# A change to a kernel

A Trainium2 kernel in raw Bass. Each change is traced through the code before it is run; then its result is given, and at the end why.

## The inputs

From the reference program:

~~~python
kernel_name = 'mk_audio_tower_d2_tok_audfeat512_r4_c8bde2'
~~~

The reference program's inputs, by name, type and shape:

~~~text
x: float32 [16, 750, 64]
L0_tok_W: float32 [128, 320]
L0_tok_b: float32 [128]
L0_tok_gamma: float32 [128]
L0_tok_beta: float32 [128]
L0_attn_Wg: float32 [384, 128]
L0_attn_bg: float32 [384]
L0_attn_Wlr: float32 [1, 128]
L0_attn_blr: float32 [1]
L0_attn_Wo: float32 [128, 128]
L0_attn_bo: float32 [128]
L0_ffn_gate_weight: float32 [128, 16]
L0_ffn_w1: float32 [16, 128, 128]
L0_ffn_b1: float32 [16, 128]
L0_ffn_w2: float32 [16, 128, 128]
L0_ffn_b2: float32 [16, 128]
L1_attn_video_embeds: float32 [64, 12, 128]
L1_attn_ln1_g: float32 [128]
L1_attn_ln1_b: float32 [128]
L1_attn_Wq: float32 [128, 128]
L1_attn_bq: float32 [128]
L1_attn_Wk: float32 [128, 128]
L1_attn_bk: float32 [128]
L1_attn_Wv: float32 [128, 128]
L1_attn_bv: float32 [128]
L1_attn_Wo: float32 [128, 128]
L1_attn_bo: float32 [128]
L1_attn_Wl: float32 [128, 128]
L1_attn_bl: float32 [128]
L1_attn_ln2_g: float32 [128]
L1_attn_ln2_b: float32 [128]
L1_attn_ln3_g: float32 [128]
L1_attn_ln3_b: float32 [128]
L1_ffn_gate_w: float32 [128, 8]
L1_ffn_gate_b: float32 [8]
L1_ffn_w1: float32 [8, 128, 256]
L1_ffn_b1: float32 [8, 256]
L1_ffn_w2: float32 [8, 256, 128]
L1_ffn_b2: float32 [8, 128]
~~~

## The kernel

This version passes the check below. Parts that the changes do not touch are left out, as marked.

~~~python
from contextlib import ExitStack
import numpy as np
import concourse.bass as bass
from concourse import mybir
ALU = mybir.AluOpType
ACT = mybir.ActivationFunctionType
F32 = mybir.dt.float32
BF16 = mybir.dt.bfloat16
AX_X = mybir.AxisListType.X
P = 128
B = 16
T_IN = 750
CTX = 5
T = T_IN - CTX + 1
C = 128
NC = 6
LAST = T - (NC - 1) * P
TP = NC * P
NCH = B * NC
PAIRS = B // 2
HALF_T = T // 2
EVEN = ((0, HALF_T + 1), (HALF_T + 1, HALF_T - 1))
GC = 3
GW = GC * P
# ... lines 25 to 29 left out
E1 = 8
NV = 64
FR = 12
NFREE = (384, T - 384)
EPS = 1e-5
def rows(c):
    return P if c < NC - 1 else LAST
class Ctx:
    pass
def phase_scope(nc, k):
# ... lines 40 to 42 left out
    def sb(name, shape, dt=F32):
        return stack.enter_context(nc.sbuf_tensor(name, shape, dt))
    def sem(name):
        taken.append(stack.enter_context(nc.semaphore(name)))
        return taken[-1]
# ... lines 48 to 52 left out
def conv_phase(nc, k):
    stack, sb, sem = phase_scope(nc, k)
    with stack:
# ... lines 56 to 58 left out
        RING = 3
        xh, xl = sb("c_xh", [P, RING, T_IN], F32R), sb("c_xl", [P, RING, T_IN], F32R)
# ... lines 61 to 68 left out
        conv_ps, conv_relu, stats = sem("conv_ps"), sem("conv_relu"), sem("conv_stats")
# ... lines 70 to 74 left out
        with nc.Block() as block:
# ... lines 76 to 124 left out
            def _(act):
# ... lines 126 to 139 left out
                for b in range(B):
                    if b + 2 < B:
                        high(b + 2)
                    for half in range(2):
                        act.wait_ge(conv_ps, 2 * b + half + 1)
                        at, wide = EVEN[half]
                        nc.scalar.activation(yT[:, b, at:at + wide], k.ps[:, b % 2 * 2 + half, 0:wide], ACT.Relu,
                                             bias=k.conv_b[:, 0:1]).then_inc(conv_relu, 1)
# ... lines 148 to 185 left out
        with nc.Block() as block:
# ... lines 187 to 190 left out
            def _(pool):
                for b in range(B):
                    pool.wait_ge(tr_ps, b + 1)
                    nc.gpsimd.tensor_scalar(yn[:, b % 2, 0:T], yT[:, b, :], bsc[:, 2:3], bsc[:, 3:4],
                                            ALU.mult, ALU.add).then_inc(yn_ready, 1)
            @block.vector
            def _(dve):
                def stats(b):
# ... lines 199 to 205 left out
                dve.wait_ge(counted, B)
            @block.tensor
            def _(pe):
                pe.sem_inc(tr_ps, 2)
# ... lines 210 to 219 left out
            def _(act):
                act.sem_inc(h_stored, 2)
                act.wait_ge(pads, 1)
                with act.Fori(0, PAIRS) as i:
                    for par in range(2):
# ... lines 225 to 229 left out
                        nc.scalar.activation(k.h[0:LAST, b, NC - 1, :],
                                             k.psf[0:LAST, o + 5 * P:o + 6 * P], ACT.Copy).then_inc(h_stored, 1)
def norm_phase(nc, k, tag, twice=False, shift=False):
    stack, sb, sem = phase_scope(nc, k)
    with stack:
# ... lines 235 to 239 left out
        with nc.Block() as block:
# ... lines 241 to 273 left out
            def _(act):
                act.wait_ge(chain, chain0 + 7)
                nc.scalar.activation(tmp[:, 2, :], tmp[:, 1, :], ACT.Sqrt, bias=k.eps[:, 0:1]).then_inc(rooted, 1)
                if twice:
                    act.wait_ge(chain, chain0 + 10)
                    nc.scalar.activation(tmp[:, 2, :], tmp[:, 3, :], ACT.Sqrt, bias=k.eps[:, 0:1]).then_inc(rooted, 1)
def over_pairs(eng, body):
# ... lines 281 to 286 stand in the diff
        self.xl = sb(tag + "xl", [P, 4, GC, P])
        self.xT = sb(tag + "xT", [P, 2, TP])
        self.normed, self.turned, self.moved = sem(tag + "normed"), sem(tag + "turned"), sem(tag + "moved")
    def norm(self, i, g, src):
        for j in range(GC):
            c = (g % 2) * GC + j
            at = i * (2 * NC) + ((g // 2) * NC + c)
# ... lines 294 to 313 left out
    def move(self, act, i, g, bank, scale=None, bias=None):
# ... lines 315 to 324 left out
def delta_phase(nc, k):
    stack, sb, sem = phase_scope(nc, k)
    with stack:
        BS = 16
        BIG = 2 * BS
# ... lines 330 to 332 left out
        xl = sb("d_xl", [P, 4, GC, P])
        yb = sb("yb", [P, 4, GC, P])
        xT = sb("d_xT", [P, 2, 2, TP])
# ... lines 336 to 379 left out
        def bc(row, n, w=P):
            return row[:, None, :].to_broadcast([P, n, w])
        def seq(t, par):
            return t[:, par * NC:(par + 1) * NC]
# ... lines 384 to 394 left out
        with nc.Block() as block:
            @block.vector
            def _(dve):
                def norm(i, g):
                    for j in range(GC):
                        c = (g % 2) * GC + j
                        at = i * (2 * NC) + ((g // 2) * NC + c)
# ... lines 402 to 469 left out
                def stats(i, par):
                    dve.wait_ge(h_ready, i * 4 + (2 * par + 2 + 4))
                    for c in range(NC):
                        at = i * (2 * NC) + (par * NC + c)
# ... lines 474 to 478 left out
                def body(i, p, before_last, last_pair):
                    q = 1 - p
                    more = not (before_last or last_pair)
                    for c in range(NC):
                        for par in range(2):
                            if c:
                                dve.wait_ge(r_ps, i * UP + ((c - 1) * 2 + par + 1))
                                nc.vector.tensor_tensor(R[:, par, :], kvl[:, p, par * NC + c, C:2 * C],
                                                        k.ps[:, par * 4, 0:P], ALU.subtract).then_inc(r_ready, 1)
                        for par in range(2):
                            dve.wait_ge(u_ps, i * 12 + (c * 2 + par + 1))
                            nc.vector.tensor_scalar(UU[:, par, P:2 * P], k.ps[:, par * 4, 0:P],
                                                    kvl[:, p, par * NC + c, 2 * C:2 * C + 1], None, ALU.mult)
                            nc.vector.tensor_copy(UU[:, par, 0:P], k.ps[:, par * 4, 0:P]).then_inc(u_ready, 1)
                        if c == 1 and not last_pair:
                            for par in range(2):
                                gram(i + 1, par)
                        if c in (3, 4) and more:
                            for g in (2 * c - 6, 2 * c - 5):
                                dve.wait_ge(turned, i * 4 + (g + 5))
                                norm(i + 2, g)
                    for par in range(2):
                        dve.wait_ge(m_ps, i * 2 + (par + 1))
                        nc.vector.tensor_tensor(bb[:, par, :], k.ps[:, par * 4, 0:P], k.bo0[:, :],
                                                ALU.add).then_inc(bb_ready, 1)
                    dve.wait_ge(bb_ready, i * 2 + 2)
                    for g in range(4):
                        par = g // 2
                        dve.wait_ge(y_ps, i * 4 + (g + 1))
                        dve.wait_ge(h_ready, i * 4 + (g + 1))
                        nc.vector.tensor_tensor(yb[:, g], k.ps[:, par * 4 + g % 2, 0:GW].rearrange("p (c t) -> p c t", t=P),
                                                bc(bb[:, par, :], GC), ALU.add).then_inc(yb_ready, 1)
                    if more:
                        part(i + 2, p, range(12))
                    if not last_pair:
                        levels(i + 1, False, p if more else None)
# ... lines 515 to 532 left out
            def _(pool):
# ... lines 534 to 545 left out
                def added(i):
# ... lines 547 to 559 left out
            def _(sp):
# ... lines 561 to 564 left out
                for i in range(PAIRS - 2):
# ... lines 566 to 568 left out
                    for b in range(P // BIG):
                        at = slice(b * BIG, (b + 1) * BIG)
# ... lines 571 to 584 left out
                    for b in range(P // BIG):
                        at = slice(b * BIG, (b + 1) * BIG)
                        sp.dma_start(D[at, :, at], k.blocks[1, b].rearrange("m j i -> j m i")).then_inc(db_out, 16)
            @block.scalar
            def _(act):
# ... lines 590 to 617 left out
                def body(i, p, before_last, last_pair):
                    q = 1 - p
                    for c in range(NC):
                        if c == 0 and not last_pair:
                            keys(i + 1, q)
                        for par in range(2):
                            act.wait_ge(sk_ps, i * 12 + (c * 2 + par + 1))
                            if c < NC - 1:
                                nc.scalar.activation(S[:, par, :], k.ps[:, par * 4 + 1, 0:P], ACT.Copy).then_inc(s_ready, 1)
                            else:
                                nc.scalar.activation(kvs[:, par, :], k.ps[:, par * 4 + 1, P:2 * P],
                                                     ACT.Copy).then_inc(kvs_ready, 1)
                        if c == 0 and not last_pair:
                            for par in range(2):
                                unit(par)
                    for par in range(2):
                        act.wait_ge(pt_ps, i * 2 + (par + 1))
                        nc.scalar.activation(PT[:, par, :], k.ps[:, par * 4, 0:P + 1], ACT.Copy).then_inc(pt_ready, 1)
                    for par in range(2):
                        act.wait_ge(m_ps, i * 2 + (par + 1))
                        nc.scalar.activation(M[:, par, :], k.ps[:, par * 4 + 1, 0:P], ACT.Copy).then_inc(m_ready, 1)
                    if not (before_last or last_pair):
                        keys_in(i + 2, p)
                    if not last_pair:
                        levels(i + 1)
# ... lines 643 to 654 left out
            def _(pe):
                def front(i, q, kind, x):
# ... lines 657 to 731 left out
                def body(i, p, before_last, last_pair):
# ... lines 733 to 790 left out
class ExpertOrder:
    TILES = 2 * E0 * CAP // P
    BATCHES = 6
    LEAD = 4
# ... lines 795 to 817 left out
    def parts(self, tile):
# ... lines 819 to 829 left out
    def front(self):
# ... lines 831 to 840 left out
    def units(self):
        out = []
        pieces, front = self.pieces(), self.front()
        N = len(pieces)
        ends = [lo + tile * P < E0 * CAP * (par + 1) == hi + tile * P for tile, par, lo, hi in pieces]
        parts = [2.5 if ends[(m + self.LEAD) % N] else 1 for m in range(N)]
        shares = [int(len(front) * sum(parts[:m]) / sum(parts)) for m in range(N)] + [len(front)]
        for at in range(self.LEAD - N, PAIRS * N):
# ... lines 849 to 872 left out
def expert_choice_phase(nc, k):
    stack, sb, sem = phase_scope(nc, k)
    with stack:
        F32R = mybir.dt.float32r
        HB = B // 2
        order = ExpertOrder()
        units = order.units()
        TILES = order.TILES
        HT = TILES * PAIRS // 2
# ... lines 882 to 905 left out
        gates = sb("gates", [P, 2 * HT])
# ... lines 907 to 912 left out
        lg_ps, lg_free, chain, expd = (sem(x) for x in ("lg_ps", "lg_free", "sm_chain", "sm_exp"))
# ... lines 914 to 918 left out
        t_ps, t_moved, hid_ps, hid_ready, o_ps, o_ready = (
# ... lines 920 to 933 left out
        with nc.Block() as block:
# ... lines 935 to 958 left out
            def _(dve):
                for i in range(HP):
                    for g in range(4):
# ... lines 962 to 964 left out
                        for j in range(GC):
                            at = chunk(i, g, j)
# ... lines 967 to 1013 left out
                for p, kind, x in units:
# ... lines 1015 to 1034 left out
                    elif kind == "added":
# ... lines 1036 to 1039 left out
                        if s == 0:
                            hh = k.h[:, b, 0:GC, :]
                            nc.vector.tensor_tensor(hh, hh, bank, ALU.add).then_inc(h_added, 1)
                        else:
                            hh = k.h[:, b, GC:NC - 1, :]
                            nc.vector.tensor_tensor(hh, hh, bank[:, 0:GC - 1, :], ALU.add)
                            hh = k.h[0:LAST, b, NC - 1, :]
# ... lines 1047 to 1080 left out
            def _(act):
                def normed(i, g):
                    act.wait_ge(nt.turned, (i - 1) * 4 + (g + 1))
                    act.wait_ge(kept[g], i * 16 * (1 + g % 2))
                    for j in range(GC):
                        at = chunk(i, g, j)
                        last = nc.scalar.activation(nt.xl[:, g, j, :], k.h[:, at // NC, at % NC, :], ACT.Identity,
                                                    bias=k.mean[:, at:at + 1], scale=k.rstd[:, at:at + 1])
                    last.then_inc(nt.normed, 1)
                def logits(i):
# ... lines 1091 to 1094 left out
                def exponent(hf):
                    act.wait_ge(chain, 5 * hf + 2)
                    part = z[:, hf * HCH:(hf + 1) * HCH, :]
                    nc.scalar.activation(part, part, ACT.Exp).then_inc(expd, 1)
# ... lines 1099 to 1272 left out
def video_phase(nc, k):
    stack, sb, sem = phase_scope(nc, k)
    with stack:
# ... lines 1276 to 1282 left out
        stats, rooted, chain, normed = sem("v_stats"), sem("v_root"), sem("v_chain"), sem("v_normed")
        vt_ps, vt_ready, k_ps, v_ps, laid, vd_ready = (
            sem(x) for x in ("vt_ps", "vt_ready", "vk_ps", "vv_ps", "v_laid", "vd_ready"))
        with nc.Block() as block:
# ... lines 1287 to 1318 left out
            def _(act):
# ... lines 1320 to 1322 left out
                nc.scalar.activation(vT[:, :], k.psf[:, 0:NC * P], ACT.Identity, scale=k.g1[:, 0:1],
                                     bias=k.b1n[:, 0:1]).then_inc(vt_ready, 1)
# ... lines 1325 to 1340 left out
def attention_phase(nc, k):
    stack, sb, sem = phase_scope(nc, k)
    with stack:
# ... lines 1344 to 1357 left out
        tree, summed, rd_ready, w_ready, a_ps, a_ready, o_ps, o_ready = (
            sem(x) for x in ("tree", "summed", "rd_ready", "aw_ready", "a_ps", "a_ready", "ao_ps", "ao_ready"))
        logged = sem("logged")
        ST = 2 * NC
# ... lines 1362 to 1379 left out
        with nc.Block() as block:
# ... lines 1381 to 1417 left out
            def _(act):
                def norm(i, g):
                    for j in range(GC):
                        c = (g % 2) * GC + j
                        at = i * ST + (g // 2) * NC + c
# ... lines 1423 to 1471 left out
            def _(pool):
                for n in range(NCH):
                    e, m = eb[:, n % 4], wide(n)
                    if n >= 2:
                        pool.wait_ge(summed, n - 1)
                    for s in range(3):
                        pool.wait_ge(e_ready, 3 * n + s + 1)
                        v = s * FB
                        nc.gpsimd.tensor_tensor(t1[:, n % 2, 0:m, 2 * s:2 * s + 2].rearrange("p t v -> p v t"),
                                                e[:, v:v + 2, 0:m], e[:, v + 2:v + 4, 0:m], ALU.add).then_inc(tree, 1)
            @block.tensor
            def _(pe):
# ... lines 1484 to 1492 left out
                for n in range(NCH + 5):
                    a = n - 4
                    logits, values = n < NCH, 0 <= a < NCH
# ... lines 1496 to 1536 left out
                    if 0 <= o < NCH:
# ... lines 1538 to 1540 left out
                        elif before:
                            pe.wait_ge(q_ready, before[0] * 4 + before[1] + 1)
                        elif o:
                            pe.wait_ge(o_ready, o)
                        nc.tensor.matmul(k.ps[:, 7, 0:P], ones[:, :], bo3[:, :], start=True, stop=False)
                        nc.tensor.matmul(k.ps[:, 7, 0:P], aT[:, o % 2, :], k.wo1[:, :],
                                         start=False, stop=True).then_inc(o_ps, 1)
# ... lines 1548 to 1554 stand in the diff
    def pair(self, last_pair):
        out = []
# ... lines 1557 to 1575 stand in the diff
    def bank(self, n):
        return (n + len(self.PROLOGUE)) % 4
    def vectors(self, pieces):
        return sum(kind in self.BY_VECTOR for kind, _, _ in pieces)
    def filled(self, i, n):
        return i * len(self.steady) + (len(self.PROLOGUE) + n + 1)
    def emptied(self, i, n, by_vector, last_pair=False):
        pieces = self.PROLOGUE + self.of(last_pair)[:n + 1]
        v, steady_v = self.vectors(pieces), self.vectors(self.steady)
        if by_vector:
            return i * steady_v + v
        return i * (len(self.steady) - steady_v) + (len(pieces) - v)
    def find(self, kind, x, par, last_pair=False):
        return next(n for n, (k, y, u) in enumerate(self.of(last_pair)) if (k, y) == (kind, x) and u // E1 == par)
def tail_phase(nc, k):
    stack, sb, sem = phase_scope(nc, k)
    with stack:
        F32R = mybir.dt.float32r
        order = TailOrder()
        PRO = len(order.PROLOGUE)
# ... lines 1596 to 1604 stand in the diff
        wl1 = sb("t_wl1", [P, C])
        stats = sb("t_stats", [P, 3, NC, 6])
        nv = sb("t_nv", [P, 4, NC])
        mean, rstd = sb("t_mean", [P, 3, NC]), sb("t_rstd", [P, 3, NC])
        lg, l2, pr, oh0, oh1 = (sb("t_" + x, [P, NC, E1]) for x in ("lg", "l2", "pr", "oh0", "oh1"))
        mx, pm = sb("t_mx", [P, 2, NC]), sb("t_pm", [P, NC])
        wt = sb("t_wt", [P, 2, P])
        minus_half = sb("t_minus_half", [P, NC])
        wT = sb("t_wT", [NC * E1, P])
        full, free, freed, o_ps, added = (sem(x) for x in ("t_full", "t_free", "t_freed", "t_o_ps", "t_added"))
        w_split, wl_ready, normed_o, normed_x = (sem(x) for x in ("t_w_split", "t_wl", "t_normed_o", "t_normed_x"))
# ... lines 1616 to 1621 stand in the diff
        b2 = k.b2_1[:].rearrange("p c d -> p (c d)")
        def bc(row):
            return row[:, None, :].to_broadcast([P, GC, P])
        def seq(i, q):
            return i * 2 + q
        def nth(i, q, each, n):
            return i * (2 * each) + (q * each + n)
# ... lines 1629 to 1632 left out
        def filled(i, kind, x, q):
            return order.filled(i, piece(kind, x, q))
        def emptied(i, kind, x, q):
            n = piece(kind, x, q)
            if n < 0:
                done = order.PROLOGUE[:n + PRO + 1]
                v = order.vectors(done)
                return v if kind in order.BY_VECTOR else len(done) - v
            return order.emptied(i, n, kind in order.BY_VECTOR)
        def group(ap):
            return ap.rearrange("p (c t) -> p c t", t=P)
        def bank_of(kind, x, q):
            return order.bank(piece(kind, x, q))
        with nc.Block() as block:
# ... lines 1647 to 1657 stand in the diff
                def norm_out(i, q):
                    for c in range(NC):
                        last = nc.vector.bn_stats(stats[:, 2, c, :], k.big[:, seq(i, q), c, :])
                    last.then_inc(small, 1)
# ... lines 1662 to 1667 left out
                def linear_sum(i, q):
                    for g in range(2):
                        dve.wait_ge(full, filled(i, "lin", g, q))
                        nc.vector.tensor_tensor(ol[:, g * GC:(g + 1) * GC, :],
                                                group(k.ps[:, bank_of("lin", g, q), 0:GW]), bc(k.bl), ALU.add).then_inc(freed, 1)
                    dve.wait_ge(freed, emptied(i, "lin", 1, q))
                    for c in range(NC):
                        last = nc.vector.bn_stats(stats[:, 0, c, :], ol[:, c, :])
                    last.then_inc(small, 1)
                def variance(i, q, w, n):
                    me, ve, mo, vo = (stats[:, w, :, x] for x in (1, 2, 4, 5))
                    dve.wait_ge(small, nth(i, q, SMALL, n))
                    nc.vector.tensor_tensor(nv[:, 0, :], me, mo, ALU.add)
                    nc.vector.tensor_tensor(nv[:, 1, :], me, mo, ALU.subtract)
                    nc.vector.tensor_tensor(nv[:, 2, :], ve, vo, ALU.add).then_inc(small, 1)
                    dve.wait_ge(small, nth(i, q, SMALL, n + 1))
                    nc.vector.tensor_scalar(mean[:, w, :], nv[:, 0, :], 0.5, None, ALU.mult)
                    nc.vector.tensor_tensor(nv[:, 3, :], nv[:, 1, :], nv[:, 1, :], ALU.mult)
                    nc.vector.tensor_scalar(nv[:, 2, :], nv[:, 2, :], 1.0 / C, EPS, ALU.mult, ALU.add).then_inc(small, 1)
                    dve.wait_ge(small, nth(i, q, SMALL, n + 2))
                    nc.vector.scalar_tensor_tensor(out=nv[:, 1, :], in0=nv[:, 3, :], scalar=0.25,
                                                   in1=nv[:, 2, :], op0=ALU.mult, op1=ALU.add).then_inc(varied, 1)
                    dve.wait_ge(rooted, nth(i, q, 3, ROOT[w]))
                def norm_sum(i, q):
# ... lines 1692 to 1694 left out
                    dve.wait_ge(small, nth(i, q, SMALL, 7))
                    for c in range(NC):
                        last = nc.vector.tensor_scalar(ol[:, c, :], ol[:, c, :], rstd[:, 0, c:c + 1],
                                                       mean[:, 0, c:c + 1], ALU.mult, ALU.add)
                        if c % GC == GC - 1:
                            last.then_inc(timed, 1)
# ... lines 1701 to 1715 stand in the diff
                            last.then_inc(normed_x, 1)
                prio = k.prio[:, None, :].to_broadcast([P, NC, E1])
                def wide(a):
                    return a[:, :, None].to_broadcast([P, NC, E1])
                def rank(i, q):
                    n = [0]
                    def link(ins):
                        n[0] += 1
                        ins.then_inc(ranked, 1)
                        dve.wait_ge(ranked, nth(i, q, RANKS, n[0]))
                    dve.wait_ge(full, filled(i, "logits", 0, q))
                    nc.vector.tensor_tensor(lg[:], k.ps[:, bank_of("logits", 0, q), 0:NC * E1].rearrange("p (c e) -> p c e", e=E1),
                                            k.gate_b[:, None, :].to_broadcast([P, NC, E1]), ALU.add).then_inc(freed, 1)
                    dve.wait_ge(freed, emptied(i, "logits", 0, q))
# ... lines 1730 to 1740 left out
                def weigh(i, q):
                    n = [RANKED]
                    def link(ins):
                        n[0] += 1
                        ins.then_inc(ranked, 1)
                        dve.wait_ge(ranked, nth(i, q, RANKS, n[0]))
                    dve.wait_ge(expd, nth(i, q, 1, 1))
                    dve.wait_ge(ranked, nth(i, q, RANKS, RANKED))
                    link(nc.vector.tensor_scalar(pm[:], mx[:, 0, :], 1.0, None, ALU.add))
                    link(nc.vector.reciprocal(mx[:, 1, :], pm[:]))
                    link(nc.vector.tensor_tensor(mx[:, 0, :], mx[:, 0, :], mx[:, 1, :], ALU.mult))
                    link(nc.vector.tensor_tensor(l2[:], oh1[:], wide(mx[:, 0, :]), ALU.mult))
                    link(nc.vector.tensor_tensor(pr[:], oh0[:], wide(mx[:, 1, :]), ALU.mult))
                    link(nc.vector.tensor_tensor(wt[:, q % 2, 0:NC * E1].rearrange("p (c e) -> p c e", e=E1), l2[:], pr[:],
# ... lines 1755 to 1761 stand in the diff
                        dve.wait_ge(full, order.filled(i, n))
                        nc.vector.tensor_tensor(hh, hh, group(k.ps[:, order.bank(n), 0:GW]), ALU.add).then_inc(freed, 1)
# ... lines 1764 to 1791 stand in the diff
                            norm_tokens(i, par + 1)
                        if e == 6 and not last_pair:
                            norm_out(i, par + 2)
                        if e == 7 and front:
                            rank(i, par + 1)
                        if u:
# ... lines 1798 to 1803 stand in the diff
                linear_sum(0, 0)
                norm_sum(0, 0)
# ... lines 1806 to 1813 stand in the diff
                    pool.wait_ge(varied, nth(i, q, 3, ROOT[w]))
                    nc.gpsimd.tensor_tensor(rstd[:, w, :], nv[:, 1, :], minus_half[:], ALU.pow).then_inc(rooted, 1)
                def front(i, q, first=False):
                    if first:
                        pool.wait_ge(w_split, 1)
                        pool.wait_ge(normed_o, 2)
                        nc.gpsimd.tensor_tensor(w1l[:], k.w1_1[:], w1h[:].bitcast(F32), ALU.subtract).then_inc(w_split, 1)
                    root(i, q, 0)
                    for g in range(2):
                        t = ol[:, g * GC:(g + 1) * GC, :]
                        pool.wait_ge(timed, nth(i, q, 2, g + 1))
                        nc.gpsimd.tensor_tensor(t, t, bc(k.g3), ALU.mult).then_inc(scaled, 1)
                        pool.wait_ge(scaled, nth(i, q, 4, 2 * g + 1))
                        nc.gpsimd.tensor_tensor(t, t, bc(k.b3n), ALU.add).then_inc(scaled, 1)
                    root(i, q, 1)
# ... lines 1829 to 1835 stand in the diff
                        root(i, 2, 2)
                        front(i, 2)
                        root(i, 3, 2)
                nc.gpsimd.memset(wt[:], 0.0).then_inc(zeroed, 1)
# ... lines 1840 to 1844 left out
                over_pairs(pool, body)
            @block.scalar
            def _(act):
                def empty(i, q, kind, x, bank):
                    if kind == "turn_o":
                        nc.scalar.activation(oT[x], k.ps[:, bank, 0:GW], ACT.Identity, scale=k.g2c[:, 0:1],
# ... lines 1851 to 1857 stand in the diff
                def body(i, last_pair):
                    for n, (kind, x, u) in enumerate(order.of(last_pair)):
                        if kind in order.BY_VECTOR:
# ... lines 1861 to 1866 stand in the diff
                        if x == 0:
                            act.wait_ge(o_ps, i * U + (u + 1))
# ... lines 1869 to 1883 stand in the diff
                def room(i, n, last_pair):
                    if n >= 4:
                        by_vector = order.of(last_pair)[n - 4][0] in order.BY_VECTOR
# ... lines 1887 to 1893 stand in the diff
                        for j in range(GC):
                            last = nc.tensor.transpose(k.ps[:, bank, j * P:(j + 1) * P], ol[:, x * GC + j, :], k.ident[:, :])
                    elif kind == "lin":
                        pe.wait_ge(free, emptied(i, "turn_o", x, q))
# ... lines 1898 to 1900 left out
                    elif kind == "turn_x":
                        pe.wait_ge(normed_x, nth(i, q, 2, x + 1))
                        for j in range(GC):
                            last = nc.tensor.transpose(k.ps[:, bank, j * P:(j + 1) * P], xl[:, x, j, :], k.ident[:, :])
                    elif kind == "logits":
# ... lines 1906 to 1912 stand in the diff
                    e = u % E1
# ... lines 1914 to 1927 stand in the diff
                        bank = order.bank(n)
                        room(i, n, last_pair)
                        if kind == "hidden":
                            f, s = divmod(x, 2)
                            g, w = par * 2 + s, NFREE[s]
                            if e == 0 and f == 0:
                                pe.wait_ge(split, nth(i, par, 2, s + 1))
                            ps = k.ps[:, bank, 0:w]
                            nc.tensor.matmul(ps, w1h[:, 2 * e + f, :], xh[:, g, 0:w], start=True, stop=False)
                            nc.tensor.matmul(ps, w1h[:, 2 * e + f, :], xlo[:, g, 0:w], start=False, stop=False)
                            nc.tensor.matmul(ps, w1l[:, 2 * e + f, :], xh[:, g, 0:w],
                                             start=False, stop=True).then_inc(full, 1)
                        elif kind == "wT":
                            pe.wait_ge(ranked, nth(i, par, RANKS, RANKS))
                            nc.tensor.transpose(k.ps[:, bank, 0:P], wt[:, par, :], k.ident[:, :]).then_inc(full, 1)
                        elif kind == "bias":
# ... lines 1944 to 1949 stand in the diff
                            if u:
                                output(i, u - 1, last_pair)
                    output(i, U - 1, last_pair)
                pe.sem_inc(o_ps, 2)
                pe.wait_ge(wl_ready, 1)
                for n, (kind, x, _) in enumerate(order.PROLOGUE):
                    if n >= 4:
                        prior = order.PROLOGUE[n - 4]
# ... lines 1958 to 1964 stand in the diff
        def sb(name, shape, dt=F32):
            return ctx.enter_context(nc.sbuf_tensor(name, shape, dt))
        k.out = out
        k.xT = a["xT"]
        k.ps = ctx.enter_context(nc.psum_tensor("banks", [P, 8, 512], F32))[:]
        k.psf = k.ps.rearrange("p b n -> p (b n)")
# ... lines 1971 to 1978 left out
        k.norm_chain, k.norm_rooted = (
            ctx.enter_context(nc.semaphore(x)) for x in ("norm_chain", "norm_rooted"))
        k.norm_past = (0, 0)
        k.stale = []
        first, rest = [], []
        def load(name, shape, dram, group=rest, dt=F32):
# ... lines 1985 to 1992 left out
        def col(name, src, group=rest):
            return load(name, [P, 1], a[src].rearrange("(p a) -> p a", a=1), group)
        def row(name, src, lo=0, n=C):
# ... lines 1996 to 1999 left out
        k.ident = load("ident", [P, P], a["ident"], first)
# ... lines 2001 to 2022 left out
        k.video = load("video", [P, NC, C], a["video"].rearrange("(c p) d -> p c d", p=P))
# ... lines 2024 to 2043 left out
        k.w1_1 = load("w1_1", [P, 2 * E1, P], a["L1_ffn_w1T"])
        k.w2_1 = load("w2_1", [P, 2 * E1, C], a["L1_ffn_w2"].rearrange("e (f p) d -> p (e f) d", p=P))
        k.b1_1 = load("b1_1", [P, 2 * E1], a["L1_ffn_b1T"])
        block_diagonal = [(k.b2_1[c * E1:(c + 1) * E1, c, :], a["L1_ffn_b2"]) for c in range(NC)]
        k.first_loads, k.rest_loads = first, rest
        k.zeroed_loads = block_diagonal + [(k.gate0[:, 0:E0], a["L0_ffn_gate_weight"])]
# ... lines 2050 to 2055 stand in the diff
        delta_phase(nc, k)
        norm_phase(nc, k, "n1", shift=True)
        expert_choice_phase(nc, k)
        norm_phase(nc, k, "n2", twice=True, shift=True)
        with ExitStack() as att:
            k.big = att.enter_context(nc.sbuf_tensor("o_all", [P, B, NC, C], F32))
# ... lines 2062 to 2118 left out
~~~

## The check

Each version is built for the chip and then run in the instruction-level simulator with its race detector on. The run must end, and the outputs must be finite and agree with the reference within bounds. A version can fail by a data race, a semaphore race, a deadlock, NaN or inf, wrong values, a read of memory that it has not written, or a refusal by the build. The simulator fills memory that was never written with NaN and refuses most reads of bytes that still belong to an earlier tile.

## Change 1, to the kernel above

~~~diff
--- before.py
+++ after.py
@@ -281,6 +281,11 @@
     with eng.Fori(0, PAIRS - 1) as i:
         body(i, False)
     body(PAIRS - 1, True)
+def first_then_pairs(eng, body):
+    body(0, False, True)
+    with eng.Fori(1, PAIRS - 1) as i:
+        body(i, False, False)
+    body(PAIRS - 1, True, False)
 class NormTranspose:
     def __init__(self, nc, k, tag, sb, sem):
         self.nc, self.k = nc, k
@@ -1548,7 +1553,7 @@
 class TailOrder:
     PROLOGUE = [("turn_o", 0, 0), ("turn_o", 1, 0), ("lin", 0, 0), ("lin", 1, 0), ("turn_x", 0, 0), ("turn_x", 1, 0),
                 ("logits", 0, 0)]
-    BY_VECTOR = ("lin", "logits", "bias")
+    BY_VECTOR = ("lin", "logits", "bias", "back")
     def __init__(self):
         self.steady, self.ending = self.pair(False), self.pair(True)
         assert len(self.steady) % 4 == 0
@@ -1557,19 +1562,22 @@
         for u in range(2 * E1):
             par, e = divmod(u, E1)
             front = not (last_pair and par)
-            out += [("hidden", x, u) for x in range(4)]
+            out += [("hidden", x, u) for x in range(2)]
+            if e == 0:
+                out.append(("wT", 0, u))
+            if e == 7 and front:
+                out.append(("logits", 0, u))
+            out += [("hidden", x, u) for x in range(2, 4)]
             if e == 0 and front:
                 out += [("turn_o", g, u) for g in range(2)]
             if e == 1 and front:
                 out += [("lin", g, u) for g in range(2)]
             if e == 2:
-                out.append(("wT", 0, u))
+                out += [("back", g, u) for g in range(2)]
             if e == 3:
                 out += [("bias", g, u) for g in range(2)]
             if e in (5, 6) and front:
                 out.append(("turn_x", e - 5, u))
-            if e == 7 and front:
-                out.append(("logits", 0, u))
         return out
     def of(self, last_pair):
         return self.ending if last_pair else self.steady
@@ -1596,9 +1604,11 @@
         w1h, w1l = sb("t_w1h", [P, 2 * E1, P], F32R), sb("t_w1l", [P, 2 * E1, P], F32R)
         xh, xlo = sb("t_xh", [P, 4, GW], F32R), sb("t_xlo", [P, 4, GW], F32R)
         xl = sb("t_xl", [P, 2, GC, P])
-        xT = sb("t_xT", [P, 4, GW])
+        xT = sb("t_xT", [P, 2, GW])
         ol = sb("t_ol", [P, NC, P])
-        hx = sb("t_hx", [P, NC, P])
+        wtb = sb("t_wtb", [P, 2, NC, P])
+        sums = sb("t_sums", [P, 2, TP])
+        parts = k.video[:].rearrange("p c d -> p (c d)")
         room = [t[:].rearrange("p e f -> p (e f)") for t in (k.w1_0, k.w2_0)]
         gb = [r[:, 0:2 * TP].rearrange("p (f t) -> p f t", f=2) for r in room]
         oT = [r[:, 2 * TP:2 * TP + GW] for r in room]
@@ -1616,6 +1626,9 @@
         small, varied, rooted, timed, scaled, summed, split = (
             sem(x) for x in ("t_small", "t_varied", "t_rooted", "t_timed", "t_scaled", "t_summed", "t_split"))
         ranked, expd, zeroed, halved = sem("t_ranked"), sem("t_expd"), sem("t_zeroed"), sem("t_halved")
+        gates_out, gates_in = sem("t_gates_out"), [sem(f"t_gates_in{q}") for q in range(2)]
+        folded, final = sem("t_folded"), sem("t_final")
+        MORE = E1 - 1
         U = 2 * E1
         SMALL, RANKS, RANKED = 10, 18, 12
         ROOT = (2, 3, 1)
@@ -1647,11 +1660,27 @@
             @block.sync
             def _(sp):
                 clear_stale(sp, k)
-                for b in range(B):
-                    sp.wait_ge(added, E1 * (b + 1) + 2)
+                def store(b):
+                    sp.wait_ge(final, b + 1)
                     sp.dma_start(k.out[b, 0:T - LAST, :].rearrange("(c p) d -> p c d", p=P),
                                  k.h[:, b, 0:NC - 1, :]).then_inc(k.stored, 16)
                     sp.dma_start(k.out[b, T - LAST:T, :], k.h[0:LAST, b, NC - 1, :]).then_inc(k.stored, 16)
+                for b in range(B):
+                    i, par = divmod(b, 2)
+                    last_pair = i == PAIRS - 1
+                    gates = k.gates[b % 2]
+                    sp.wait_ge(free, order.emptied(i, order.find("wT", 0, par, last_pair), False, last_pair))
+                    sp.dma_start(gates, wT[:]).then_inc(gates_out, 16)
+                    sp.wait_ge(gates_out, 16 * (b + 2))
+                    for e in range(E1):
+                        n = b * E1 + e
+                        if n >= 2:
+                            sp.wait_ge(added, n + 1)
+                        row = gates.rearrange("(c e) t -> e c t", e=E1)[e]
+                        sp.dma_start(wtb[:, n % 2], row.partition_broadcast(P)).then_inc(gates_in[n % 2], 16)
+                        if e == 5 and b:
+                            store(b - 1)
+                store(B - 1)
                 sp.wait_ge(k.stored, 32 * B)
             @block.vector
             def _(dve):
@@ -1701,15 +1730,16 @@
                 def norm_tokens(i, q):
                     for g in range(2):
                         dve.wait_ge(scaled, nth(i, q, 4, 2 * g + 2))
-                        nc.vector.tensor_tensor(hx[:, g * GC:(g + 1) * GC, :], k.h[:, seq(i, q), g * GC:(g + 1) * GC, :],
-                                                ol[:, g * GC:(g + 1) * GC, :], ALU.add).then_inc(summed, 1)
+                        hh = k.h[:, seq(i, q), g * GC:(g + 1) * GC, :]
+                        nc.vector.tensor_tensor(hh, hh, ol[:, g * GC:(g + 1) * GC, :], ALU.add).then_inc(summed, 1)
                     dve.wait_ge(summed, nth(i, q, 2, 2))
+                    nc.vector.memset(nv[:, 3, :], 0.0)
                     for c in range(NC):
-                        last = nc.vector.bn_stats(stats[:, 1, c, :], hx[:, c, :])
+                        last = nc.vector.bn_stats(stats[:, 1, c, :], k.h[:, seq(i, q), c, :])
                     last.then_inc(small, 1)
                     variance(i, q, 1, 8)
                     for c in range(NC):
-                        last = nc.vector.tensor_scalar(xl[:, c // GC, c % GC, :], hx[:, c, :],
+                        last = nc.vector.tensor_scalar(xl[:, c // GC, c % GC, :], k.h[:, seq(i, q), c, :],
                                                        mean[:, 1, c:c + 1], rstd[:, 1, c:c + 1],
                                                        ALU.subtract, ALU.mult)
                         if c % GC == GC - 1:
@@ -1755,7 +1785,6 @@
                                                  ALU.add))
                     assert n[0] == RANKS
                 def bias(i, q, last_pair):
-                    dve.wait_ge(added, i * U + (q * E1 + 2 + 2))
                     for g in range(2):
                         hh = k.h[:, seq(i, q), g * GC:(g + 1) * GC, :]
                         n = order.find("bias", g, q, last_pair)
@@ -1764,28 +1793,55 @@
                 def gated(i, u, last_pair):
                     par, e = divmod(u, E1)
                     dve.wait_ge(o_ps, i * U + (u + 3))
+                    dve.wait_ge(gates_in[u % 2], i * (8 * U) + 16 * (u // 2 + 1))
                     if e:
-                        dve.wait_ge(added, i * U + (u + 2))
-                    if e == 2:
-                        dve.wait_ge(freed, order.emptied(i, order.find("bias", 1, par, last_pair), True, last_pair))
-                    for c in range(NC):
-                        n = rows(c)
-                        o = 2048 + (u % 2) * 1024 + c * P
-                        hh = k.h[0:n, seq(i, par), c, :]
-                        last = nc.vector.scalar_tensor_tensor(out=hh, in0=k.psf[0:n, o:o + P],
-                                                              scalar=wt[0:n, par, c * E1 + e:c * E1 + e + 1],
-                                                              in1=hh if e else hx[0:n, c, :], op0=ALU.mult, op1=ALU.add)
+                        dve.wait_ge(folded, i * (2 * MORE) + (par * MORE + e))
+                    acc = sums[:, par]
+                    gate = wtb[:, u % 2].rearrange("p c t -> p (c t)")
+                    for s in range(2):
+                        at = slice(s * GW, s * GW + NFREE[s])
+                        last = nc.vector.tensor_tensor(parts[:, at] if e else acc[:, at],
+                                                       k.ps[:, 4 + u % 2 * 2 + s, 0:NFREE[s]], gate[:, at], ALU.mult)
                     last.then_inc(added, 1)
-                def body(i, last_pair):
+                    if e:
+                        dve.wait_ge(added, i * U + (u + 3))
+                        for s in range(2):
+                            at = slice(s * GW, s * GW + NFREE[s])
+                            last = nc.vector.tensor_tensor(acc[:, at], acc[:, at], parts[:, at], ALU.add)
+                        last.then_inc(folded, 1)
+                def returned(b, i, n, last_pair, biased):
+                    dve.wait_ge(freed, biased)
+                    bank = group(k.ps[:, order.bank(n), 0:GW])
+                    dve.wait_ge(full, order.filled(i, n))
+                    hh = k.h[:, b, 0:GC, :]
+                    nc.vector.tensor_tensor(hh, hh, bank, ALU.add).then_inc(freed, 1)
+                    bank = group(k.ps[:, order.bank(n + 1), 0:GW])
+                    dve.wait_ge(full, order.filled(i, n + 1))
+                    hh = k.h[:, b, GC:NC - 1, :]
+                    nc.vector.tensor_tensor(hh, hh, bank[:, 0:GC - 1, :], ALU.add).then_inc(final, 1)
+                    hh = k.h[0:LAST, b, NC - 1, :]
+                    nc.vector.tensor_tensor(hh, hh, bank[0:LAST, GC - 1, :], ALU.add).then_inc(freed, 1)
+                def back(i, par, last_pair, first):
+                    n = order.find("back", 0, par, last_pair)
+                    if first and par == 0:
+                        dve.sem_inc(freed, 2)
+                    elif par:
+                        returned(seq(i, 0), i, n, last_pair,
+                                 order.emptied(i, order.find("bias", 1, 0, last_pair), True, last_pair))
+                    else:
+                        returned(seq(i, -1), i, n, last_pair, order.emptied(i, -1, True) - 1)
+                def body(i, last_pair, first):
                     for u in range(U):
                         par, e = divmod(u, E1)
                         front = not (last_pair and par)
-                        if e == 1:
+                        if e == 0:
                             weigh(i, par)
-                            if front:
-                                linear_sum(i, par + 1)
+                        if e == 1 and front:
+                            linear_sum(i, par + 1)
                         if e == 2 and front:
                             norm_sum(i, par + 1)
+                        if e == 2:
+                            back(i, par, last_pair, first)
                         if e == 3:
                             bias(i, par, last_pair)
                         if e == 4 and front:
@@ -1798,6 +1854,7 @@
                             gated(i, u - 1, last_pair)
                     gated(i, U - 1, last_pair)
                 dve.sem_inc(added, 2)
+                dve.sem_inc(folded, 1)
                 dve.wait_ge(zeroed, 1)
                 nc.vector.tensor_tensor(wl1[:], k.wl[:], k.ident[:], ALU.add).then_inc(wl_ready, 1)
                 norm_out(0, 0)
@@ -1806,8 +1863,11 @@
                 norm_tokens(0, 0)
                 norm_out(0, 1)
                 rank(0, 0)
-                over_pairs(dve, body)
-                dve.wait_ge(added, B * E1 + 2)
+                first_then_pairs(dve, body)
+                end = len(order.ending)
+                returned(B - 1, PAIRS - 1, end, True,
+                         order.emptied(PAIRS - 1, order.find("bias", 1, 1, True), True, True))
+                dve.wait_ge(freed, order.emptied(PAIRS - 1, end - 1, True, True) + 2)
             @block.gpsimd
             def _(pool):
                 def root(i, q, w):
@@ -1829,7 +1889,7 @@
                     for g in range(2):
                         x = q % 2 * 2 + g
                         pool.wait_ge(free, emptied(i, "turn_x", g, q))
-                        nc.gpsimd.tensor_tensor(xlo[:, x], xT[:, x], xh[:, x].bitcast(F32), ALU.subtract).then_inc(split, 1)
+                        nc.gpsimd.tensor_tensor(xlo[:, x], xT[:, g], xh[:, x].bitcast(F32), ALU.subtract).then_inc(split, 1)
                 def body(i, last_pair):
                     front(i, 1)
                     if not last_pair:
@@ -1851,7 +1911,7 @@
                                              bias=k.b2c[:, 0:1]).then_inc(free, 1)
                     elif kind == "turn_x":
                         at = q % 2 * 2 + x
-                        nc.scalar.activation(xT[:, at], k.ps[:, bank, 0:GW], ACT.Copy)
+                        nc.scalar.activation(xT[:, x], k.ps[:, bank, 0:GW], ACT.Copy)
                         nc.scalar.activation(xh[:, at], k.ps[:, bank, 0:GW], ACT.Copy).then_inc(free, 1)
                     elif kind == "wT":
                         nc.scalar.activation(wT[:], k.ps[0:NC * E1, bank, 0:P], ACT.Copy).then_inc(free, 1)
@@ -1861,6 +1921,8 @@
                             continue
                         par, e = divmod(u, E1)
                         act.wait_ge(full, order.filled(i, n))
+                        if kind == "wT":
+                            act.wait_ge(gates_out, i * 32 + (par * 16 + 16))
                         if kind != "hidden":
                             empty(i, par + 1, kind, x, order.bank(n))
                             continue
@@ -1869,15 +1931,19 @@
                         f, s = divmod(x, 2)
                         nc.scalar.activation(gb[u % 2][:, f, s * GW:s * GW + NFREE[s]], k.ps[:, order.bank(n), 0:NFREE[s]],
                                              ACT.Relu, bias=k.b1_1[:, 2 * e + f:2 * e + f + 1]).then_inc(free, 1)
-                        if x == 3 and e == 0:
-                            act.wait_ge(ranked, nth(i, par, RANKS, RANKED))
-                            nc.scalar.activation(mx[:, 0, :], pm[:], ACT.Exp).then_inc(expd, 1)
+                        if x == 3 and e == E1 - 1 and not (last_pair and par):
+                            exponent(i, par + 1)
+                def exponent(i, q):
+                    act.wait_ge(ranked, nth(i, q, RANKS, RANKED))
+                    nc.scalar.activation(mx[:, 0, :], pm[:], ACT.Exp).then_inc(expd, 1)
+                act.sem_inc(gates_out, 16)
                 nc.scalar.preload_act_table_set("exp_and_others")
                 nc.scalar.activation(w1h[:], k.w1_1[:], ACT.Copy).then_inc(w_split, 1)
                 for n, (kind, x, _) in enumerate(order.PROLOGUE):
                     if kind not in order.BY_VECTOR:
                         act.wait_ge(full, n + 1)
                         empty(0, 0, kind, x, n % 4)
+                exponent(0, 0)
                 over_pairs(act, body)
             @block.tensor
             def _(pe):
@@ -1887,7 +1953,7 @@
                         pe.wait_ge(freed if by_vector else free, order.emptied(i, n - 4, by_vector, last_pair))
                     else:
                         pe.wait_ge(free, order.emptied(i, -1, False))
-                        pe.wait_ge(freed, order.emptied(i, -1, True) - (n < 3))
+                        pe.wait_ge(freed, order.emptied(i, -1, True) - (n < 1))
                 def fill(i, q, kind, x, bank):
                     if kind == "turn_o":
                         pe.wait_ge(normed_o, nth(i, q, 2, x + 1))
@@ -1906,7 +1972,7 @@
                         pe.wait_ge(free, emptied(i, "turn_x", 1, q))
                         for c in range(NC):
                             last = nc.tensor.matmul(k.ps[:, bank, c * E1:(c + 1) * E1],
-                                                    xT[:, q % 2 * 2 + c // GC, (c % GC) * P:(c % GC + 1) * P],
+                                                    xT[:, c // GC, (c % GC) * P:(c % GC + 1) * P],
                                                     k.gate1[:, :], start=True, stop=True)
                     last.then_inc(full, 1)
                 def output(i, u, last_pair):
@@ -1914,14 +1980,21 @@
                     done = max(n for n, (kind, _, v) in enumerate(order.of(last_pair)) if kind == "hidden" and v == u)
                     pe.wait_ge(free, order.emptied(i, done, False, last_pair))
                     pe.wait_ge(added, i * U + (u + 1))
-                    for c in range(NC):
+                    for s in range(2):
+                        w = NFREE[s]
+                        for f in range(2):
+                            last = nc.tensor.matmul(k.ps[:, 4 + u % 2 * 2 + s, 0:w], k.w2_1[:, 2 * e + f, :],
+                                                    gb[u % 2][:, f, s * GW:s * GW + w], start=(f == 0), stop=(f == 1))
+                    last.then_inc(o_ps, 1)
+                def turn_back(par, x, bank):
+                    acc = sums[:, par]
+                    for j in range(GC):
+                        c = x * GC + j
                         n = rows(c)
-                        o = 2048 + (u % 2) * 1024 + c * P
-                        for f in range(2):
-                            last = nc.tensor.matmul(k.psf[0:n, o:o + P], gb[u % 2][:, f, c * P:c * P + n],
-                                                    k.w2_1[:, 2 * e + f, :], start=(f == 0), stop=(f == 1))
-                    last.then_inc(o_ps, 1)
-                def body(i, last_pair):
+                        last = nc.tensor.transpose(k.ps[0:n, bank, j * P:(j + 1) * P], acc[:, c * P:c * P + n],
+                                                   k.ident[:, :])
+                    last.then_inc(full, 1)
+                def body(i, last_pair, first):
                     pieces = order.of(last_pair)
                     for n, (kind, x, u) in enumerate(pieces):
                         par, e = divmod(u, E1)
@@ -1944,6 +2017,12 @@
                             pe.wait_ge(free, order.emptied(i, order.find("wT", 0, par, last_pair), False, last_pair))
                             nc.tensor.matmul(k.ps[:, bank, 0:GW], wT[:, :], b2[:, x * GW:(x + 1) * GW],
                                              start=True, stop=True).then_inc(full, 1)
+                        elif kind == "back":
+                            if first and par == 0:
+                                pe.sem_inc(full, 1)
+                            else:
+                                pe.wait_ge(folded, i * (2 * MORE) + (par * MORE + 1))
+                                turn_back(1 - par, x, bank)
                         else:
                             fill(i, par + 1, kind, x, bank)
                         if n + 1 == len(pieces) or pieces[n + 1][2] != u:
@@ -1958,7 +2037,12 @@
                         pe.wait_ge(freed if prior[0] in order.BY_VECTOR else free, emptied(0, prior[0], prior[1], 0))
                     fill(0, 0, kind, x, n % 4)
                 pe.wait_ge(w_split, 2)
-                over_pairs(pe, body)
+                first_then_pairs(pe, body)
+                end = len(order.ending)
+                pe.wait_ge(free, order.emptied(PAIRS - 1, end - 1, False, True))
+                pe.wait_ge(folded, B * MORE + 1)
+                for x in range(2):
+                    turn_back(1, x, order.bank(end + x))
 def audio_tower(nc, a, out):
     k = Ctx()
     with ExitStack() as ctx:
@@ -2050,6 +2134,7 @@
         k.identb = sb("identb", [P, P], BF16)
         k.xs = nc.dram_tensor("xs", (B * T, C), F32, kind="Internal").ap()
         k.blocks = nc.dram_tensor("blocks", (2, 4, 12, 32, 32), F32, kind="Internal").ap()
+        k.gates = nc.dram_tensor("token_gates", (2, NC * E1, P), F32, kind="Internal").ap()
         k.lists = nc.dram_tensor("lists", (2, 2, E0 * (B // 2) * CAP), F32, kind="Internal").ap()
         conv_phase(nc, k)
         norm_phase(nc, k, "n0")
~~~

### Trace

**1. Hunks in order.**
- `first_then_pairs`: body(0), loop 1..6, body(7).
- `TailOrder`: `back` joins `BY_VECTOR`. `wT` moves to e=0 and `logits` between hidden 1 and 2.
- Buffers: `xT` halves, `hx` goes, `wtb`, `sums` and `parts` (over `k.video`) arrive.
- Semaphores `gates_out`, `gates_in[2]`, `folded`, `final`.
- Sync: `store(b)` waits `final`; gate rows go through DRAM `k.gates`.
- Vector: `norm_tokens` updates `k.h` in place and gains a memset; `bias` loses a wait; `gated` becomes multiply plus fold; `returned`, `back` and a tail are new.
- Pool and scalar: `xT[:, g]`, a `gates_out` wait, a moved `exponent`.
- Tensor: a `room` constant, transposed `output`, `turn_back`, a tail.

**2. Piece counts.** Steady has 64 hidden, 4 turn_o, 4 lin, 2 wT, 4 back, 4 bias, 4 turn_x and 2 logits, so 88, divisible by 4. Ending drops 7 pieces, so 81. `room`: a steady pair ends hidden1, logits, hidden2, hidden3. Piece 0 reuses hidden1's bank, and piece 1 reuses that of logits. `(n < 1)` relaxes piece 0 only. At pair 0, piece 0 reuses lin 1, the second vector piece of three: 3-1=2. Both agree.

**3. Space.** The net growth is 12288-3072-3072 = 6144 bytes per partition. The full total cannot be formed from the printed lines.

**4. Gate transfer.** At b=0 the scalar engine incs `gates_out` by 16, so its wait for 16 passes. `wT` is copied, SP stores it and waits for 32. At b=1 the scalar wait is 32, meaning the earlier DMA has read `wT`. The row view is [6,128] broadcast to [128,6,128], matching `wtb[:, n % 2]`, and row c*8+e agrees with `wt`'s "(c e)" order. DMA n needs `added >= n+1`. `added` is 2 at start and j+3 after gated j, so gated n-2 is done and the slot is free. `gates_in` parity: u=0 waits 16, u=15 waits 128, the next pair adds 8*16=128. Rewriting `k.gates[b%2]` follows gated 8b-3, past all rows of b-2. Each in-flight slot has its own semaphore.

**5. Multiply and fold.** e=0 writes `sums[par]`; e=1 waits `folded` for i*14+par*7+1, which the initial 1 meets at i=0, par=0. It writes `parts`, waits `added` u+3, then folds. e=7 waits 7 and makes 8. For par=1, e=1 wants 8. Columns 0:384 and 384:746 fit the PSUM writes of `output`, whose operands are [128,128] and [128,w]. Banks 4+u%2*2+s are reused after gated u-2 through `added >= u+1`. `sums[par]` is rewritten only after its transposes, because vector's `returned` has waited on `full` for them. `turn_back` reads 640:746 in the last chunk, so no unwritten column is read.

**6. `k.h` in place and the memset.** Does `bn_stats` read stale `k.h`? `dve.wait_ge(summed, nth(i, q, 2, 2))` closes that. The memset of `nv[:, 3, :]` is followed by bn_stats with `small`; `variance` waits `small` before writing that row. The old reader of row 3 stands earlier in the same FIFO, with its `varied` increment and a `rooted` wait between it and the memset. It does no harm.

**7. Halved `xT`.** Sequence q+1 overwrites `xT[:, x]` at e=5 and 6. Pool's read for q precedes `split`, which PE awaited at e=0 before those transposes; PE's logits for q stand earlier in PE order, where matmuls complete in order. The scalar wait on `full` carries both.

**8. Cycles.** `weigh` at e=0 needs `expd`, incremented after hidden 3 of the previous e=7; that exponent needs `rank`, which needs logits placed before hidden 2. PE's wT waits for `weigh`, and vector reaches `weigh` without needing wT. `back` at e=2 waits for PE's transpose, which waits for the e=7 fold, issued earlier in vector's order. The last SP trip, n=127, needs gated 125. No cycle appears.

**9. Placeholders in pair 0.** `pe.sem_inc(full, 1)` stands after hidden 3 of u=2, whose matmul also increments `full`. `room` for it waits only for hidden 0 of u=2. If the increment runs on the sequencer, the Trainium skill's PSUM page says it can fire while a matmul is in flight, and scalar's count for hidden 3 could be met early. The printed lines do not show how this call is implemented, so this stays possible. The vector-side `sem_inc(freed, 2)` comes after `linear_sum` has waited out its own `freed` increments.

**10. The store against `returned`.** The writes end with

`nc.vector.tensor_tensor(hh, hh, bank[:, 0:GC - 1, :], ALU.add).then_inc(final, 1)`

and then

`hh = k.h[0:LAST, b, NC - 1, :]` with `.then_inc(freed, 1)`.

So `final` announces chunks 0 to 4 while chunk 5 is still to be added. `store` waits only `final, b + 1`, and its second DMA reads `k.h[0:LAST, b, NC - 1, :]`. Does another wait cover chunk 5? For b=0, the store happens in SP's b=1, e=5, n=13, after `added >= 14`, which is gated 11. Vector issues gated 11 in iteration e=4, after `back` at e=2, and its FIFO makes the chunk 5 add earlier. A middle trip, b=7 stored at n=69, has gated 67 in the same position. Those are covered by accident of position.

**11. The last store.** After the loop SP has waited `added >= 128`, gated 125. `store(B - 1)` then waits `final >= 16`. The sixteenth increment comes from vector's closing `returned(B - 1, ...)`, on the chunks 3 and 4 add. The next vector instruction reads and writes `k.h[0:106, 15, 5, :]` and signals only `freed`. SP waits on no `freed`; vector's own closing wait on it does not hold SP back. Between `final` and the second DMA there is only the issue of the first DMA, which is no ordering. The DMA's read and the vector write share bytes with no semaphore between them.

**12. Other tail lines.** Pieces 81 and 82 use banks (81+7)%4=0 and 1, whose earlier users are hidden pieces 77 and 78; the final `free` wait covers them. `biased` at par=0 is the start count less 1, dropping only the logits that follow bias. These counts hold.

**13. Weighing.** The final chunk of sequence 15 is read by DMA unordered with the last add, in every schedule as far as semaphores go. The `full` placeholder is met earlier but depends on an unseen implementation. The values may even be right by luck of DMA latency, but the race detector should report the two accesses. The forecast is a data race on `k.h[0:LAST, 15, 5, :]`.

Verdict before the run: it fails with a data race (chance of passing: 12 in 100).

### Result

The version failed with a semaphore race.

~~~text
SemaphoreRace: PE (I-24733) increments semaphore 242:t_full from 24 to 25 and is not ordered after Activation (I-24145)'s wait for it >= 22, which can be met by PE (I-24723) (incremented it to 22) and also by this update: on hardware the wait may pass after either.
~~~

## Trying a fix

Step 9 found it: PE's placeholder (I-24733) takes `t_full` from 24 to 25 without waiting for PE's 22nd increment (I-24723), which Activation (I-24145) awaits. It must follow the increments already due. The unordered last store of steps 10 and 11 is mended too.

~~~diff
--- before.py
+++ after.py
@@ -1681,4 +1681,5 @@
                         if e == 5 and b:
                             store(b - 1)
+                sp.wait_ge(freed, order.emptied(PAIRS - 1, len(order.ending) - 1, True, True) + 2)
                 store(B - 1)
                 sp.wait_ge(k.stored, 32 * B)
@@ -2020,4 +2021,5 @@
                         elif kind == "back":
                             if first and par == 0:
+                                pe.wait_ge(full, order.filled(i, n - 1))
                                 pe.sem_inc(full, 1)
                             else:
~~~

For piece 17 the new wait asks for 17 - 1 + 8 = 24, all due from earlier PE work, so it cannot block; piece 18 asks for 25. Both placeholders then follow every increment that an earlier wait counted. SP's new wait uses vector's own closing total on `freed`, reached after the chunk 5 add. The risk is another fault later in the run, since this one appeared in pair 0. Chance of passing: 77 in 100.

The patched version passed the check.

The pass confirms that a PE wait on `full` before each placeholder ends the reported race; the patched version was not run on a chip. This is a cure. It gives up letting PE's sequencer run ahead of hidden 3 of u=2 in pair 0, and SP's wait holds both DMAs of the last store until the chunk 5 add. The `freed` wait before `store(B - 1)` was not tested alone. The other stores still rely on position.

## Why change 1 failed

The Trainium skill's PSUM page says that semaphore ops run on the sequencer, which waits for earlier instructions to be dispatched, not completed. For a `wait_ge` on increments of 1, as on `full` here, an increment that the wait did not count is safe only when it is ordered after that wait or after the increments that the wait counted. `room` puts piece 17 behind scalar's wait for 21 and no later one, so the placeholder was behind neither for the count of hidden 1. Before the change, the printed increments of `full` all rode on PE instructions, and matmuls complete in program order. A chip could be harmed too: scalar may read a bank that PE is still writing, giving wrong values or a PSUM collision (not run).

The trace in hindsight. Step 9 found the place, `pe.sem_inc(full, 1)`, and the right bound, hidden 0 of u=2. It then left the case open because the printed lines "do not show how this call is implemented". The PSUM page already classes semaphore ops as sequencer instructions. Counting n=17 as 25 against scalar's outstanding waits for 22 to 24 would have closed it. It named only hidden 3 as exposed; hidden 1 and 2 are exposed as well.

Step 13 ranked this below a fault at the very end of the run, although the placeholder comes in pair 0. The fault of steps 10 and 11, `final` incremented before the last chunk's add, stands in the code, but no run reported it. In the patched version SP waits before the last store for vector's closing total on `freed`, which includes that add. The recounted sums of steps 2, 3, 4 and 12 hold.

To carry over. When a skipped piece is replaced by a bare `sem_inc` on a semaphore otherwise counted by matmul completions, list every lower count whose waiter is not yet known to have passed and whose own increments are not yet known to have landed; the sequencer's increment can meet any of them early. Ordering it after either one is enough.
